# A change to a kernel

A Trainium2 kernel in raw Bass. Each change is traced through the code before it is run; then its result is given, and at the end why.

## The inputs

From the reference program:

~~~python
kernel_name = 'mk_perceiver_d2_seqx_r2_6d8007'
~~~

The reference program's inputs, by name, type and shape:

~~~text
x: float32 [32, 32, 512]
ctx_1024: float32 [32, 257, 512]
L0_xattn_Wq: float32 [512, 512]
L0_xattn_bq: float32 [512]
L0_xattn_Wk: float32 [512, 512]
L0_xattn_bk: float32 [512]
L0_xattn_Wv: float32 [512, 512]
L0_xattn_bv: float32 [512]
L0_attn_ln_gamma: float32 [512]
L0_attn_ln_beta: float32 [512]
L0_attn_w_qkv: float32 [3072, 512]
L0_attn_w_out: float32 [512, 1024]
L0_attn_b_out: float32 [512]
L0_ffn_gate_w: float32 [16, 512]
L0_ffn_gate_bias: float32 [16]
L0_ffn_w1: float32 [16, 256, 512]
L0_ffn_w2: float32 [16, 512, 256]
L0_ffn_w3: float32 [16, 256, 512]
L0_ffn_ws1: float32 [256, 512]
L0_ffn_ws2: float32 [512, 256]
L0_ffn_ws3: float32 [256, 512]
L1_xattn_W_Q: float32 [512, 512]
L1_xattn_b_Q: float32 [512]
L1_xattn_W_K: float32 [512, 512]
L1_xattn_b_K: float32 [512]
L1_xattn_W_V: float32 [512, 512]
L1_xattn_b_V: float32 [512]
L1_xattn_W_O: float32 [512, 512]
L1_xattn_b_O: float32 [512]
L1_attn_wq: float32 [512, 64]
L1_attn_wk: float32 [512, 64]
L1_attn_wv: float32 [512, 64]
L1_attn_fcq_w: float32 [64, 1024]
L1_attn_fcq_b: float32 [1024]
L1_attn_fck_w: float32 [64, 1024]
L1_attn_fck_b: float32 [1024]
L1_attn_fcv_w: float32 [64, 1024]
L1_attn_fcv_b: float32 [1024]
L1_attn_fco_w: float32 [1024, 512]
L1_attn_fco_b: float32 [512]
L1_ffn_w12: float32 [8, 2048, 512]
L1_ffn_w3: float32 [8, 512, 1024]
L1_ffn_gate_w: float32 [8, 512]
~~~

## The kernel

This version passes the check below. Parts that the changes do not touch are left out, as marked.

~~~python
from contextlib import ExitStack
import numpy as np
import concourse.bass as bass
from concourse import mybir
F32 = mybir.dt.float32
F32R = mybir.dt.float32r
U32 = mybir.dt.uint32
ALU = mybir.AluOpType
ACT = mybir.ActivationFunctionType
AX_X = mybir.AxisListType.X
P = 128
B, NQ, D = 32, 32, 512
S = 257
SE = 258
T = B * NQ
NT = T // P
SEQ = P // NQ
# ... lines 18 to 20 left out
DH = 64
HH = 8
# ... lines 23 to 25 left out
XH, XD = 16, 32
# ... lines 27 to 34 left out
class Links:
    def __init__(self, engine, sem):
        self.engine, self.sem, self.done, self.turn, self.k, self.per = engine, sem, 0, 0, 0, 0
# ... lines 38 to 42 left out
    def link(self, instruction):
        instruction.then_inc(self.sem, 1)
        self.k += 1
        self.engine.wait_ge(self.sem, self.turn + (self.done + self.k))
# ... lines 47 to 49 left out
    def __init__(self, tensor, size, at=0):
        self.tensor, self.size, self.at = tensor, size, at
    def take(self, *shape):
        n = int(np.prod(shape))
        at, self.at = self.at, self.at + n + n % 2
        assert self.at <= self.size, ("arena", self.at, self.size)
        ap = self.tensor[:, at:at + n]
        if len(shape) > 1:
            names = "abcd"[:len(shape)]
            ap = ap.rearrange(f"p ({' '.join(names)}) -> p {' '.join(names)}", **dict(zip(names, shape)))
        return ap
def build(nc, d, out):
    with ExitStack() as ctx:
# ... lines 63 to 65 left out
        def sem(name):
            layer_sems.append(nc.alloc_semaphore(name=name))
            return layer_sems[-1]
# ... lines 69 to 92 left out
        ones, earlier = sb("ones", [P, P], F32R), sb("earlier", [P, P], F32R)
# ... lines 94 to 100 left out
        s_x, s_id = sem("x_loaded"), sem("ident_made")
# ... lines 102 to 119 left out
        def row_statistics(eng, sem_added, count, passed, n):
            eng.wait_ge(sem_added, count)
            eng.sem_inc(passed, 1)
            dve.bn_stats(stats[:, n, :], x[:, n, :])
        def layer_norm(tag, affine=None, ahead=None, rows=None):
# ... lines 125 to 130 left out
            s_gain, s_stats, s_mom, s_root = (sem(f"{tag}_{n}") for n in ("gain", "statistics", "moments", "root"))
            s_xn, s_turned, s_hi, s_lo, s_links = (sem(f"{tag}_{n}") for n in ("normed", "turned", "high", "low", "links"))
            s_rows = [sem(f"{tag}_rows_stored{u}") for u in range(L)] if rows is not None else None
            with nc.Block() as block:
                @block.sync
                def _(eng):
                    if ahead and rows is not None:
                        programs, loads, splits = ahead
                        programs[0](eng, loads)
                    if rows is not None:
                        for u in range(L):
                            eng.sem_inc(s_rows[u], 16)
                        with eng.Fori(0, NT // L) as i:
                            for u in range(L):
                                eng.wait_ge(s_xn, L * i + u + 1)
                                eng.dma_start(rows.rearrange("(t p) d -> t p d", p=P)[L * i + u],
# ... lines 147 to 152 left out
                    if ahead and rows is None:
# ... lines 154 to 161 left out
                def _(eng):
# ... lines 163 to 178 left out
                    def normalise(n, u, k):
                        eng.wait_ge(s_turned, n + 1)
                        if rows is not None:
# ... lines 182 to 193 left out
                    eng.sem_inc(s_lo, L)
# ... lines 195 to 207 left out
                def _(eng):
# ... lines 209 to 213 left out
                    def high_part(n, u):
                        eng.wait_ge(s_turned, n + 1 + L)
                        act.activation(xh[:, :, bass.ts(n, P)], chunks(banks[:, u, :]), ACT.Copy).then_inc(s_hi, 1)
# ... lines 217 to 228 left out
                def _(eng):
                    eng.sem_inc(s_turned, L)
# ... lines 231 to 239 left out
        def split_programs(tag, weights, staging):
            s_ld = [sem(f"{tag}_weight{k}") for k in range(len(weights))]
            s_hi = [sem(f"{tag}_high{k}") for k in range(len(weights))]
            s_w = [sem(f"{tag}_split{k}") for k in range(len(weights))]
# ... lines 244 to 249 left out
            def high(eng, which=range(len(weights))):
                for k in which:
                    eng.wait_ge(s_ld[k], 16)
                    act.activation(weights[k][0], staging[k % slots], ACT.Copy).then_inc(s_hi[k], 1)
# ... lines 254 to 261 left out
        def cross_one_head():
# ... lines 263 to 277 left out
            s_ctxT = [sem(f"xa_ctxT{j}") for j in range(SEQ)]
            s_sc, s_bk = sem("xa_scores"), sem("xa_bk_split")
# ... lines 280 to 285 left out
            s_b, s_mm, s_hi, s_out = sem("xa_biases"), sem("xa_product"), sem("xa_high"), sem("xa_taken")
# ... lines 287 to 289 left out
            with nc.Block() as block:
# ... lines 291 to 335 left out
                def _(eng):
                    for j, (h, kind, c) in enumerate(jobs):
# ... lines 338 to 340 left out
                        cols = slice(c * P, (c + 1) * P)
                        tok = slice(h * HALF, (h + 1) * HALF)
# ... lines 343 to 369 left out
            pt = [f.take(3, P) for _ in range(2)]
# ... lines 371 to 374 left out
            s_ctx = [sem(f"xa_ctx{j}") for j in range(SEQ)]
            s_passed, s_cl, s_own, s_last = (sem(f"xa_{n}") for n in ("passed", "last_rows", "own", "p_last"))
            (s_qg, s_bias, s_exp, s_tp, s_pt, s_pv, s_a, s_at, s_ah, s_al, s_o, s_x, s_links) = (
                sem(f"xa_{n}") for n in ("q_tile", "bias", "exp", "p_turned", "p_kept", "pv", "a_kept",
                                         "a_turned", "a_high", "a_low", "out", "x_added", "links"))
            with nc.Block() as block:
# ... lines 381 to 394 left out
                def _(eng):
                    pool.memset(own, 1.0).then_inc(s_own, 1)
                    eng.wait_ge(s_own, 1)
                    pool.affine_select(out=own, in_=own, compare_op=ALU.is_ge, fill=0.0, base=0,
                                       pattern=[[-NQ, SEQ]], channel_multiplier=1).then_inc(s_own, 1)
                    eng.wait_ge(s_own, 2)
                    pool.affine_select(out=own, in_=own, compare_op=ALU.is_gt, fill=0.0, base=NQ,
                                       pattern=[[NQ, SEQ]], channel_multiplier=-1).then_inc(s_own, 1)
                @block.scalar
                def _(eng):
                    def q_tile(n, u):
                        eng.wait_ge(s_sc, SEQ * n + SEQ)
                        act.activation(qg[u], qp[:, :, bass.ts(n, P)], ACT.Copy).then_inc(s_qg, 1)
# ... lines 408 to 411 left out
                    def a_high(n, u):
                        eng.wait_ge(s_at, n + 1)
                        act.activation(at[u][0], chunks(banks[:, 6, :]), ACT.Copy).then_inc(s_ah, 1)
                    eng.sem_inc(s_exp, LEAD)
# ... lines 416 to 427 left out
                def _(eng):
                    links = Links(eng, s_links)
                    eng.sem_inc(s_pt, LEAD)
                    eng.sem_inc(s_a, LEAD)
                    eng.sem_inc(s_al, 1)
                    eng.sem_inc(s_x, 1)
                    def softmax_top(n, u):
                        eng.wait_ge(s_sc, SEQ * n + 3 * SEQ)
                        links.link(dve.reduce_max(mx[:, u:u + 1], banks[:, u, 0:S], AX_X))
                        sh = shift[:, bass.ds(n, 1)]
                        links.link(dve.tensor_tensor(top[:, u:u + 1], mx[:, u:u + 1], sh, ALU.add))
                        dve.tensor_scalar(bias[:, u:u + 1], top[:, u:u + 1], sh, -scale, ALU.subtract,
# ... lines 440 to 443 left out
                    def keep_p(n, u):
                        eng.wait_ge(s_tp, n + 1)
                        dve.reciprocal(rinv[:, u:u + 1], rs[:, u:u + 1])
                        dve.tensor_copy(pt[u][:, 0:2, :], banks[:, 2 + u, 0:2 * P].rearrange("p (k t) -> p k t", k=2))
                        dve.tensor_copy(pt[u][0:SEQ, 2, :], banks[0:SEQ, 2 + u, 2 * P:3 * P]).then_inc(s_pt, 1)
# ... lines 449 to 455 left out
                    def add(n, u):
# ... lines 457 to 459 left out
                        row_statistics(eng, s_x, n + 2, s_passed, n)
# ... lines 461 to 487 left out
                def _(eng):
                    eng.sem_inc(s_sc, 2 * SEQ)
                    eng.sem_inc(s_pv, SEQ)
                    def scores(n, u):
                        eng.wait_ge(s_qg, n + 1)
                        eng.wait_ge(s_exp, n + 1)
                        for j in range(SEQ):
                            eng.wait_ge(s_ctxT[j], 16 * n + 16)
                            for c in range(DC):
                                ins = pe.matmul(banks[NQ * j:NQ * j + NQ, u, 0:S], qg[u][:, c, NQ * j:NQ * j + NQ],
# ... lines 498 to 505 left out
                    def p_ctx(n, u):
# ... lines 507 to 509 left out
                        pe.matmul(banks[:, 4 + u, :], pt[u][0:SEQ, 2, :], cl[0:SEQ, :], start=True, stop=False)
                        for j in range(SEQ):
                            eng.wait_ge(s_ctx[j], 16 * n + 16)
                            for k in range(2):
                                ins = pe.matmul(banks[NQ * j:NQ * j + NQ, 4 + u, :],
                                                pt[u][:, k, NQ * j:NQ * j + NQ], cn[j][:, k, :],
# ... lines 516 to 548 left out
        def self_attention(tag, low_rank):
            scale = float(DH) ** -0.5
            HD = HH * DH
# ... lines 552 to 554 left out
            zero_off = [f.take(HH, P) for _ in range(2)]
            mask, ss = f.take(HH, NQ), [f.take(HH, NQ) for _ in range(2)]
# ... lines 557 to 562 left out
            s_c = sem(f"{tag}_constants")
            s_cl = sem(f"{tag}_constant_loads")
            pb = zero_off
            first_half = half_weights(tag, low_rank, 0, HD, EC, f1, r1, rqk, rv)
            if low_rank:
# ... lines 568 to 572 left out
                s_mm, s_hi, s_lo = sem(f"{tag}0_product"), sem(f"{tag}0_high"), sem(f"{tag}0_low")
# ... lines 574 to 584 left out
            def constants(eng):
                for u in range(2):
                    pool.memset(pb[u], 0.0)
                if not low_rank:
# ... lines 589 to 591 left out
                    for j in range(SEQ):
                        eng.wait_ge(s_c, j + 1)
                        m = mask[NQ * j:NQ * j + NQ]
                        pool.affine_select(out=m, in_=m, compare_op=ALU.is_ge, fill=0.0, base=0,
                                           pattern=[[0, HH], [-1, NQ]], channel_multiplier=1).then_inc(s_c, 1)
                    eng.wait_ge(s_c, SEQ + 1)
            if low_rank:
              with nc.Block() as block:
# ... lines 600 to 608 left out
                def _(eng):
                    for j, (h, k) in enumerate(jobs):
                        eng.wait_ge(s_mm, j + 1)
                        own = slice(0, DH if k else P)
                        act.activation((rqk, rv)[k][0][own, h * HALF:(h + 1) * HALF], banks[own, j, :],
                                       ACT.Copy).then_inc(s_hi, 1)
# ... lines 615 to 617 left out
                def _(eng):
                    for j, (h, k) in enumerate(jobs):
                        eng.wait_ge(s_hi, j + 1)
                        tok, own = slice(h * HALF, (h + 1) * HALF), slice(0, DH if k else P)
# ... lines 622 to 627 left out
                def _(eng):
                    eng.wait_ge(s_w[0], 1)
                    for j, (h, k) in enumerate(jobs):
                        tok = slice(h * HALF, (h + 1) * HALF)
# ... lines 632 to 636 left out
            for hh, (buffers, programs) in enumerate((first_half, second_half)):
                half_of_heads(tag, low_rank, hh, scale, HD, EC, bo, pb, mask, ss, bqc, bkc, rqk, rv, buffers,
                              programs, second_half[1] if hh == 0 else None, constant_loads, constants)
        def half_weights(tag, low_rank, hh, HD, EC, f1, r1, rqk, rv):
# ... lines 641 to 644 left out
            heads = slice(hh * HD, (hh + 1) * HD)
# ... lines 646 to 651 left out
                wqk = (r.take(HD), r.take(HD))
                weights = [(*wqk, d["L1_attn_fcqk"][:, heads]), (*wv, d["L1_attn_fcv"][:, heads]),
                           (*wo, d["L1_attn_fco_w"][heads, :].rearrange("(c p) n -> p c n", p=P))]
                staging = [tail[:, 0, :], tail[:, 1, :], staging[1]]
                w = (wqk, wqk, wv, wo)
            else:
                wv, r2 = (r.take(DC, HD), r.take(DC, HD)), r.at
                wk, wq = ((r.take(DC, HD), r.take(DC, HD)) for _ in range(2))
                qkv, inner = d["L0_attn_w_qkvT"], 2 * HD
                def part(k):
                    return qkv[:, k * inner + hh * HD:k * inner + (hh + 1) * HD].rearrange("(c p) n -> p c n", p=P)
                weights = [(*wq, part(0)), (*wk, part(1)), (*wv, part(2)),
                           (*wo, d["L0_attn_w_outT"][heads, :].rearrange("(c p) n -> p c n", p=P))]
                w = (wq, wk, wv, wo)
            if hh == 0:
                programs = split_programs(name, weights, staging)
            else:
                programs = (split_programs(name, weights[:1], staging[:1]),
                            split_programs(name + "r", weights[1:], staging[1:]))
            return (qt, kt, f2, r2, w), programs
        def half_of_heads(tag, low_rank, hh, scale, HD, EC, bo, pb, mask, ss, bqc, bkc, rqk, rv, buffers, programs,
                          following, constant_loads, constants):
            name = f"{tag}{hh + 1}"
            heads = slice(hh * HD, (hh + 1) * HD)
            qt, kt, f2, r2, (wq, wk, wv, wo) = buffers
            wqk = wq
            s_w = programs[3] if hh == 0 else programs[0][3] + programs[1][3]
            s_mm, s_out = sem(f"{name}_qk_product"), sem(f"{name}_qk_taken")
            jobs = [(k, e, h) for k in range(2) for e in range(EC) for h in range(NHALF)]
            NB = 4
            with nc.Block() as block:
                rest = ((2,) if low_rank else (1, 2, 3)) if hh == 0 else None
                @block.sync
                def _(eng):
                    if hh:
                        programs[1][0](eng)
                    elif not low_rank:
                        programs[0](eng, (3,))
                        constant_loads(eng)
                @block.gpsimd
                def _(eng):
                    if hh:
                        programs[1][2](eng)
                    else:
                        if not low_rank:
                            constants(eng)
                        programs[2](eng, rest)
                @block.scalar
                def _(eng):
                    if hh:
                        programs[1][1](eng)
                    else:
                        programs[1](eng, rest)
                @block.vector
                def _(eng):
                    for j, (k, e, h) in enumerate(jobs):
                        eng.wait_ge(s_mm, j + 1)
                        dst = (qt, kt)[k][:, e, h * HALF:(h + 1) * HALF]
                        if low_rank:
                            b = (bqc, bkc)[k][:, hh * EC + e:hh * EC + e + 1]
                            ins = dve.tensor_scalar(dst, banks[:, j % NB, :], b, None, ALU.add)
                        else:
                            ins = dve.tensor_copy(dst, banks[:, j % NB, :])
                        ins.then_inc(s_out, 1)
                @block.tensor
                def _(eng):
                    for j, (k, e, h) in enumerate(jobs):
                        if j >= NB:
                            eng.wait_ge(s_out, j - NB + 1)
                        cols, tok = slice(e * P, (e + 1) * P), slice(h * HALF, (h + 1) * HALF)
                        eng.wait_ge(s_w[0 if low_rank else k], 1)
                        if low_rank:
                            rows = slice(DH * k, DH * k + DH)
                            ins = mm3(banks[:, j % NB, :], wqk[0][rows, cols], wqk[1][rows, cols],
                                      rqk[0][rows, tok], rqk[1][rows, tok])
                        else:
                            w = (wq, wk)[k]
                            for c in range(DC):
                                ins = mm3(banks[:, j % NB, :], w[0][:, c, cols], w[1][:, c, cols], xh[:, c, tok],
                                          xl[:, c, tok], c == 0, c == DC - 1)
# ... lines 732 to 745 stand in the diff
                    before(i)
                    for u in range(2):
                        step(2 * i + u, u)
                    after()
                for n in range(NT - 4, NT):
                    step(n, n % 2)
            def there(n):
                return not isinstance(n, int) or n < NT
            with nc.Block() as block:
                if hh == 0:
                    @block.sync
                    def _(eng):
                        following[0][0](eng)
                @block.gpsimd
                def _(eng):
                    def x_tile(n, u):
                        eng.wait_ge(s_v, n + 1)
                        eng.wait_ge(s_w[0], 1)
                        for part in range(2):
                            if low_rank:
                                ins = pool.tensor_copy(xg[u][part], src[part][:, bass.ts(n, P)])
                            else:
                                ins = pool.tensor_copy(xg[u][part], src[part][:, :, bass.ts(n, P)])
                        ins.then_inc(s_g, 1)
                        if hh == 0:
                            pool.tensor_tensor(x[:, n, :], x[:, n, :], bo, ALU.add).then_inc(s_xb, 1)
                    x_tile(0, 0)
                    x_tile(1, 1)
                    if hh == 0:
                        following[0][2](eng)
                    with pool.Fori(0, NT // 2 - 1) as i:
                        for u in range(2):
                            x_tile(2 * i + u + 2, u)
                @block.scalar
                def _(eng):
                    def qk_tile(n, u):
                        eng.wait_ge(s_s, n + 1)
                        act.activation(qg[u], qt[:, :, bass.ts(n, P)], ACT.Copy)
                        act.activation(kg[u], kt[:, :, bass.ts(n, P)], ACT.Copy).then_inc(s_qk, 1)
                    def exps(n, u):
                        eng.wait_ge(s_sh, n + 1)
                        act.activation(ex[u], sh[u], ACT.Exp, scale=scale).then_inc(s_ex, 1)
                    def keep_v(n, u):
                        eng.wait_ge(s_v, n + 1 + LEAD)
                        eng.wait_ge(s_o, n + 1)
                        act.activation(vg[u], chunks(banks[:, 4 * u, :]), ACT.Copy).then_inc(s_vg, 1)
                    def o_high(n, u):
                        eng.wait_ge(s_o, n + 1 + LEAD)
                        act.activation(ot[u][0], chunks(banks[:, 4 * u + 3, :]), ACT.Copy).then_inc(s_oh, 1)
                    def step(n, u):
                        o_high(n, u)
                        if there(n + 1):
                            keep_v(n + 1, 1 - u)
                        if there(n + 2):
# ... lines 800 to 809 stand in the diff
                        following[0][1](eng)
                    all_steps(act, step)
                @block.vector
                def _(eng):
                    links = Links(eng, s_links)
                    eng.sem_inc(s_xa, LEAD)
                    def shifted(n, u):
                        bs = banks[:, 4 * u + 1:4 * u + 3, 0:EC * NQ].rearrange("p k (h t) -> p k h t", h=EC)
                        def by_bank(ap):
                            return ap.rearrange("p (k h) t -> p k h t", k=2)
                        eng.wait_ge(s_s, n + 1 + LEAD)
                        eng.sem_inc(s_passed, 1)
                        tops = mx[:, u, :].rearrange("p (k h) -> p k h", k=2)
                        if low_rank:
                            source = bs
                        else:
                            source = by_bank(ss[u])
                            links.link(dve.copy_predicated(source, by_bank(mask).bitcast(U32), bs))
                        links.link(dve.reduce_max(tops, source, AX_X))
                        dve.tensor_tensor(by_bank(sh[u]), source, tops.unsqueeze(3).to_broadcast([P, 2, EC, NQ]),
                                          ALU.subtract).then_inc(s_sh, 1)
                    def o_low(n, u):
                        eng.wait_ge(s_oh, n + 1)
                        dve.tensor_tensor(ot[u][1], chunks(banks[:, 4 * u + 3, :]), ot[u][0].bitcast(F32),
                                          ALU.subtract).then_inc(s_ol, 1)
                    def turned(n, u):
                        eng.wait_ge(s_ex, n + 1)
                        links.link(dve.reduce_sum(sums[:, u, :], ex[u], AX_X))
# ... lines 838 to 847 stand in the diff
                            eng.wait_ge(s_xb, n + 1)
                        dve.tensor_tensor(x[:, n, :], banks[:, 4 * u, :], x[:, n, :], ALU.add).then_inc(s_xa, 1)
                        if hh:
                            row_statistics(eng, s_xa, n + 1 + LEAD, s_passed, n)
                    STEPS = 4 if low_rank else 5
                    def step(n, u):
                        o_low(n, u)
                        if there(n + 2):
                            shifted(n + 2, u)
                            turned(n + 2, u)
                        add(n, u)
                    links.enter(0, 2 * STEPS)
                    for n in range(2):
                        shifted(n, n)
                        turned(n, n)
                    links.leave(1)
                    all_steps(dve, step, lambda i: links.enter(i, 2 * STEPS), lambda: links.leave(NT // 2 - 2))
                @block.tensor
                def _(eng):
                    eng.sem_inc(s_s, LEAD)
                    eng.sem_inc(s_v, LEAD)
                    eng.sem_inc(s_o, LEAD)
                    def scores(n, u):
                        eng.wait_ge(s_qk, n + 1)
                        eng.sem_inc(s_began, 1)
                        for c in range(EC):
                            for j in range(SEQ):
                                own = slice(NQ * j, NQ * j + NQ)
                                for k in range(2):
                                    rows = slice(DH * k, DH * k + DH)
                                    ins = pe.matmul(banks[own, 4 * u + 1 + k, c * NQ:(c + 1) * NQ],
                                                    qg[u][rows, c, own], kg[u][rows, c, own], start=True, stop=True)
                        ins.then_inc(s_s, 1)
                    def values(n, u):
                        eng.wait_ge(s_g, n + 1)
                        eng.wait_ge(s_xa, n + 1)
                        if low_rank:
                            ins = mm3(banks[:, 4 * u, :], xg[u][0][0:DH + 1], xg[u][1][0:DH + 1], wv[0][0:DH + 1], wv[1][0:DH + 1])
                        else:
                            for c in range(DC):
                                ins = mm3(banks[:, 4 * u, :], xg[u][0][:, c, :], xg[u][1][:, c, :], wv[0][:, c, :],
                                          wv[1][:, c, :], c == 0, c == DC - 1)
                        ins.then_inc(s_v, 1)
                    def p_v(n, u):
                        eng.wait_ge(s_vg, n + 1)
                        eng.wait_ge(s_pb, n + 1)
                        for h in range(HH):
                            rows = slice(DH * (h % 2), DH * (h % 2) + DH)
                            v = vg[u].rearrange("p c t -> p (c t)")
                            ins = pe.matmul(banks[rows, 4 * u + 3, (h // 2) * P:(h // 2 + 1) * P],
                                            v[:, h * DH:(h + 1) * DH], pb[u][:, (h % 2) * 4 + h // 2, :],
                                            start=True, stop=True)
                        ins.then_inc(s_o, 1)
                    def output(n, u):
                        eng.wait_ge(s_ol, n + 1)
                        for c in range(EC):
                            ins = mm3(banks[:, 4 * u, :], ot[u][0][:, c, :], ot[u][1][:, c, :], wo[0][:, c, :],
                                      wo[1][:, c, :], c == 0, c == EC - 1)
                        ins.then_inc(s_y, 1)
                    def step(n, u):
                        p_v(n, u)
                        if there(n + 2):
                            scores(n + 2, u)
                        if there(n + 1):
                            values(n + 1, 1 - u)
                        output(n, u)
                    scores(0, 0)
                    scores(1, 1)
                    values(0, 0)
                    all_steps(pe, step)
        class Plan:
            def __init__(self, layer):
                self.layer, self.experts, self.choices = layer, (E0, E1)[layer], (K0, K1)[layer]
                self.routed = (self.choices * T + self.experts * (CAP - 1)) // CAP
                self.shared = layer == 0
                self.kinds = self.choices + self.shared
                self.tiles = self.routed + (T // CAP if self.shared else 0)
                self.units = (I0, I1)[layer] // P
                f = Area(fa, F_SIZE)
                self.slot = f.take(self.kinds, NT)
                self.weight = f.take(self.kinds, NT)
                self.token = f.take(2 * self.tiles)
                self.expert = f.take(self.tiles)
                self.at = f.at
        def routing(tag, plan, norm):
            layer, E, K = plan.layer, plan.experts, plan.choices
            KN, H = plan.kinds * NT, 2 * plan.tiles
            f = Area(fa, F_SIZE, plan.at)
            gate, gbias = f.take(DC, P), f.take(E)
            logits = f.take(T)
            lg, sc, sel, t1 = (f.take(NT, E) for _ in range(4))
            r = Area(ra, R_SIZE)
            gate_high, gate_low, kept = r.take(DC, P), r.take(DC, P), r.take(NT, E)
            gt, eq = f.take(NT, E, E), f.take(NT, E, E)
            tri = f.take(E, E)
            gm, gk = f.take(NT, G0), f.take(NT, G0)
            mx, sm, rank = f.take(NT), f.take(NT), f.take(NT, E)
            before, end, first_slot = f.take(E), f.take(E), f.take(NT, E)
            need = [f.take(E) for _ in range(T // CAP)]
            choice_slot, choice_weight = f.take(plan.kinds, NT, E), f.take(plan.kinds, NT, E)
            slot, group, place, bits = (f.take(plan.kinds, NT) for _ in range(4))
            from_zero, ids = f.take(P), f.take(NT)
            in_block, in_place = r.take(KN, H), r.take(KN, P)
            tile_end, tile_expert = f.take(plan.tiles, E), f.take(plan.tiles)
            s_ld, s_tri, s_clear, s_gate, s_mm, s_act, s_in, s_kept, s_spread, s_links = (
                sem(f"{tag}_{n}") for n in ("gate", "earlier", "cleared", "gate_split", "products", "activated", "shifted",
                                            "kept", "spread", "links"))
            def compare(links, v, n, dst):
                a4, b4 = gt[:, :, 0:n, 0:n], eq[:, :, 0:n, 0:n]
                if n == E:
                    a4, b4 = gt, eq
                other = v.unsqueeze(2).to_broadcast([P, NT, n, n])
                own = v.unsqueeze(3).to_broadcast([P, NT, n, n])
                dve.tensor_tensor(a4, other, own, ALU.is_gt)
                links.link(dve.tensor_tensor(b4, other, own, ALU.is_equal))
                links.link(dve.tensor_tensor(b4, b4, tri[:, 0:n, 0:n].unsqueeze(1).to_broadcast([P, NT, n, n]),
                                             ALU.mult))
                links.link(dve.tensor_tensor(a4, a4, b4, ALU.add))
                links.link(dve.reduce_sum(dst, a4, AX_X))
            def load_gate(eng, _):
                if layer == 0:
                    eng.dma_start(gbias, d["L0_ffn_gate_bias"].partition_broadcast(P)).then_inc(s_ld, 16)
                eng.wait_ge(s_clear, 1)
                eng.dma_start(gate[:, :, 0:E], d["L0_ffn_gateT" if layer == 0 else "L1_ffn_gateT"]
                              .rearrange("(c p) e -> p c e", p=P)).then_inc(s_ld, 16)
            def gate_highs(eng, which):
                if which:
                    eng.wait_ge(s_ld, 32 if layer == 0 else 16)
                    act.activation(gate_high, gate, ACT.Copy).then_inc(s_gate, 1)
# ... lines 977 to 987 left out
            layer_norm(norm, ahead=((load_gate, gate_highs, gate_lows), (0,), (0,)), rows=normed_dram)
            with nc.Block() as block:
                @block.scalar
                def _(eng):
                    eng.wait_ge(s_mm, 1)
                    act.activation(logits[0:E].rearrange("e (h t) -> e h t", h=NHALF), banks[0:E, 4:4 + NHALF, :],
                                   ACT.Copy).then_inc(s_act, 1)
# ... lines 995 to 1002 left out
                def _(eng):
# ... lines 1004 to 1061 left out
                    for k in range(plan.kinds):
                        own = slice(k * NT, (k + 1) * NT)
# ... lines 1064 to 1081 left out
                def _(eng):
                    eng.wait_ge(s_gate, 2)
                    for h in range(NHALF):
                        tok = slice(h * HALF, (h + 1) * HALF)
# ... lines 1086 to 1108 left out
        def experts(tag, plan, w, to=None):
# ... lines 1110 to 1120 left out
            s_ld = [sem(f"{tag}_loaded{b}") for b in range(W)]
            s_rows = [gather_sem(f"{tag}_rows{u}") for u in range(2)]
            s_stored = [sem(f"{tag}_stored{u}") for u in range(2)]
            (s_wh, s_wp, s_wd, s_h, s_sg, s_hf, s_hh, s_hl, s_y, s_kept, s_ids, s_passed, s_turned, s_xh, s_xl) = (
                sem(f"{tag}_{n}") for n in ("w_high", "w_low_pool", "w_low_vector", "h_products", "silu", "h", "h_high",
                                            "h_low", "y", "y_kept", "ids", "passed", "turned", "x_high", "x_low"))
# ... lines 1127 to 1141 left out
            if plan.shared:
                s_got += [sem(f"{tag}_shared_y_rows{m}") for m in range(2)]
            s_links = sem(f"{tag}_sum_links")
# ... lines 1145 to 1172 left out
            def there(n, limit):
                return not isinstance(n, int) or n < limit
# ... lines 1175 to 1180 left out
            with nc.Block() as block:
                @block.sync
                def _(eng):
# ... lines 1184 to 1197 left out
                    if to is not None:
                        s_out = sem("x_stored")
                        for half in range(2):
                            eng.wait_ge(s_links, (half + 1) * plan.choices)
                            own = slice(half * QUARTER, (half + 1) * QUARTER)
# ... lines 1203 to 1205 left out
                def _(eng):
                    def gather(j, u):
                        eng.wait_ge(s_turned, j + 1)
                        eng.sem_inc(s_passed, 1)
                        pool.tensor_copy(ids[u].bitcast(U32), plan.token.bitcast(U32)[:, bass.ts(j, 2)]).then_inc(s_ids, 1)
                        eng.wait_ge(s_ids, j + 1)
                        eng.sem_inc(s_passed, 1)
# ... lines 1213 to 1219 left out
                    eng.sem_inc(s_wp, W)
# ... lines 1221 to 1225 left out
                    def tile(j, u, i):
                        for q in range(U):
                            if there(U * j + q + W - 1, POOL_UNITS):
                                weights_low(U * j + q + (W - 1), (U * u + q + W - 1) % W)
                            if q == TURN and there(j + 3, TILES):
# ... lines 1231 to 1241 left out
                def _(eng):
                    def weights_high(n, b, k):
                        eng.wait_ge(s_ld[b], 16 * k + 16)
                        eng.wait_ge(s_y, n + 1)
                        act.activation(wh[b], st[b], ACT.Copy).then_inc(s_wh, 1)
                    def rows_high(j, u):
                        eng.wait_ge(s_turned, j + 1 + LEAD)
                        act.activation(gh[u].rearrange("p c (s t) -> p s c t", s=2),
                                       banks[:, XB:XB + 2, :].rearrange("p s (c t) -> p s c t", c=DC),
                                       ACT.Copy).then_inc(s_xh, 1)
                    def keep_y(j, u, i):
                        eng.wait_ge(s_y, U * j + W)
                        eng.wait_ge(s_stored[1 - u], 16 * (i + u))
                        act.activation(ys[1 - u], banks[:, YB:YB + 2, :], ACT.Copy).then_inc(s_kept, 1)
# ... lines 1256 to 1258 left out
                    def hidden(n, b):
# ... lines 1260 to 1263 left out
                        act.activation(hh_[b], hf[b], ACT.Copy).then_inc(s_hh, 1)
                    eng.sem_inc(s_kept, 1)
                    for u in range(2):
                        eng.sem_inc(s_stored[u], 16)
# ... lines 1268 to 1271 left out
                    def tile(j, u, i):
                        for q in range(U):
# ... lines 1274 to 1277 left out
                            if q == TURN and there(j + 1, TILES):
                                rows_high(j + 1, 1 - u)
                            if there(n + W - 1, total):
# ... lines 1281 to 1286 left out
                def _(eng):
                    def weights_low(n, b):
                        eng.wait_ge(s_wh, n + 1)
                        if not there(n, POOL_UNITS):
# ... lines 1291 to 1295 left out
                    def rows_low(j, u):
                        eng.wait_ge(s_xh, j + 1)
                        for s in range(2):
                            cols = slice(s * P, (s + 1) * P)
# ... lines 1300 to 1302 left out
                    eng.sem_inc(s_wd, W)
                    eng.sem_inc(s_hf, LEAD)
                    eng.sem_inc(s_xl, 1)
# ... lines 1306 to 1309 left out
                    def tile(j, u, i):
                        for q in range(U):
# ... lines 1312 to 1316 left out
                            if q == TURN and there(j + 1, TILES):
                                rows_low(j + 1, 1 - u)
                            if there(n + W - 1, total):
# ... lines 1320 to 1328 left out
                def _(eng):
                    eng.sem_inc(s_y, W)
                    eng.sem_inc(s_turned, LEAD)
                    def turn(j, u, i):
                        eng.wait_ge(s_rows[u], 32 * i + 32)
                        eng.wait_ge(s_xl, j + 1)
                        for s in range(2):
                            for c in range(DC):
                                cols = slice(c * P, (c + 1) * P)
                                ins = pe.transpose(banks[:, XB + s, cols], xt[u][:, s, cols], ident[:])
                        ins.then_inc(s_turned, 1)
                    def up(n, j, u, q, b):
# ... lines 1341 to 1344 left out
                        for k in range(2):
                            for c in range(DC):
                                cols = slice(c * P, (c + 1) * P)
# ... lines 1348 to 1350 left out
                    def down(n, j, q, b):
# ... lines 1352 to 1355 left out
                        for s in range(2):
                            cols = slice(s * P, (s + 1) * P)
# ... lines 1358 to 1360 left out
                    def tile(j, u, i):
                        for q in range(U):
                            n = U * j + q
                            if q == TURN and there(j + 1, TILES):
# ... lines 1365 to 1367 left out
                            elif there(j + 1, TILES):
# ... lines 1369 to 1373 left out
        def cross_heads():
# ... lines 1375 to 1378 left out
            own, spread, diag, v_last = f.take(4), f.take(P), f.take(NQ), f.take(DC, B)
            qg = [f.take(DC, NQ) for _ in range(2)]
# ... lines 1381 to 1391 left out
            s_b, s_mm, s_out = sem("xb_biases"), sem("xb_product"), sem("xb_taken")
            s_zero, s_own = sem("xb_zeros"), sem("xb_own_heads")
            s_ld = [sem(f"xb_ctx{u}") for u in range(2)]
# ... lines 1395 to 1397 left out
            with nc.Block() as block:
# ... lines 1399 to 1445 left out
                def _(eng):
                    eng.wait_ge(s_w[0], 1)
                    for j, job in enumerate(jobs):
# ... lines 1449 to 1457 left out
                        else:
                            e, h = job
                            cols, tok = slice(e * P, (e + 1) * P), slice(h * HALF, (h + 1) * HALF)
# ... lines 1461 to 1467 left out
            p_last = [f.take(DC, NQ) for _ in range(2)]
            o_last = f.take(DC, NQ)
            pr = [f.take(DC, SE) for _ in range(2)]
            pt, ot = f.take(2, D), f.take(DC, P)
# ... lines 1472 to 1474 left out
            s_norm, s_pl, s_bc, s_ol1 = (sem(f"xb_{n}") for n in ("normed", "p_last", "p_last_spread", "o_last"))
            (s_ch, s_cl, s_kp, s_vp, s_k, s_v, s_qb, s_sc, s_bias, s_ex, s_rinv, s_pn, s_t, s_ta, s_td, s_pv,
             s_o, s_oh, s_ol, s_y, s_x, s_links) = (
                sem(f"xb_{n}") for n in (
# ... lines 1479 to 1481 left out
            s_passed, s_began = sem("xb_passed"), sem("xb_scores_began")
            SC = 2
            T0, T1 = 6, 7
            with nc.Block() as block:
# ... lines 1486 to 1493 left out
                def _(eng):
                    eng.sem_inc(s_cl, LEAD)
# ... lines 1496 to 1498 left out
                    def step(m, u, after):
                        eng.wait_ge(s_sc, m + 1)
                        pool.tensor_copy(qg[u], qt[:, :, bass.ts(m, NQ)]).then_inc(s_qb, 1)
# ... lines 1502 to 1508 left out
                        eng.sem_inc(s_norm, 1)
                        shape = [P, DC, NQ]
# ... lines 1511 to 1520 left out
                def _(eng):
                    def ctx_high(half, n, u):
# ... lines 1523 to 1525 left out
                        act.activation(cx[u][0], stg[u], ACT.Copy).then_inc(s_ch, 1)
# ... lines 1527 to 1539 left out
                    def keep_p(n):
                        eng.wait_ge(s_t, 2 * n + 1)
                        act.activation(pt[:, 0, :], banks[:, T0, :], ACT.Copy).then_inc(s_ta, 1)
# ... lines 1543 to 1551 left out
                    def tile_out(g):
                        eng.wait_ge(s_o, SEQ * g + (SEQ + 1))
                        eng.wait_ge(s_y, g + 1)
                        act.activation(oh, ot, ACT.Copy).then_inc(s_oh, 1)
                    eng.sem_inc(s_ta, 1)
# ... lines 1557 to 1568 left out
                def _(eng):
# ... lines 1570 to 1583 left out
                    def step(g, j, after):
# ... lines 1585 to 1588 left out
                        dve.tensor_copy(pt[:, 1, :], banks[:, T1, :]).then_inc(s_td, 1)
                        eng.wait_ge(s_bc, n + 1)
                        dve.tensor_tensor(o_last, banks[:, 0, 0:P].rearrange("p (c q) -> p c q", c=DC),
                                          v_last[:, :, bass.ds(n, 1)].to_broadcast([P, DC, NQ]), ALU.mult).then_inc(s_ol1, 1)
# ... lines 1593 to 1597 left out
                        eng.sem_inc(s_passed, 1)
                        o = chunks(banks[:, T1, :])
                        for h in range(4):
                            rows = slice(XD * h, XD * h + XD)
                            ins = dve.tensor_tensor(ot[rows, :, NQ * j:NQ * j + NQ], o[rows, :, rows], o_last[rows], ALU.add)
                        ins.then_inc(s_o, 1)
                    def tile_out(g):
# ... lines 1605 to 1609 left out
                        row_statistics(eng, s_x, g + 2, s_passed, g)
                    eng.sem_inc(s_x, 1)
                    eng.sem_inc(s_o, 1)
                    eng.sem_inc(s_ol1, 1)
# ... lines 1614 to 1626 left out
                def _(eng):
                    eng.sem_inc(s_vp, 2)
                    eng.sem_inc(s_y, 1)
                    eng.sem_inc(s_sc, LEAD)
                    eng.sem_inc(s_pv, LEAD)
                    def keys_values(m, u, before=None):
# ... lines 1633 to 1636 left out
                        for e in range(DC):
                            if e >= 2:
                                eng.wait_ge(s_k, DC * m + (e - 1))
                            cols = slice(e * P, (e + 1) * P)
# ... lines 1641 to 1646 left out
                        for k in range(2):
                            eng.wait_ge(s_k, DC * m + (k + 3))
                            for c in range(DC):
                                rows = slice(k * P, (k + 1) * P)
                                ins = mm3(banks[:, k, :], cx[u][0][:, c, rows], cx[u][1][:, c, rows], wv[0][:, c, :],
                                          wv[1][:, c, :], c == 0, c == DC - 1)
                            ins.then_inc(s_vp, 1)
                    def scores(m, u):
# ... lines 1655 to 1658 left out
                        eng.sem_inc(s_began, 1)
                        for c in range(DC):
                            out = slice(XD * c, XD * c + XD)
                            for i in range(DC):
                                rows = slice(XD * i, XD * i + XD)
                                ins = pe.matmul(banks[out, SC + i, 0:S], qg[u][rows, c, :], kt[u][rows, c, 0:S], start=True,
# ... lines 1665 to 1682 left out
                    def p_v(g, j):
# ... lines 1684 to 1687 left out
                        for c in range(DC):
                            cols = slice(c * P, (c + 1) * P)
                            for k in range(2):
                                ins = pe.matmul(banks[:, T1, cols], v[u][:, k, cols], pt[:, k, cols], start=k == 0,
# ... lines 1692 to 1739 left out
        if stage != "F":
            s_out = sem("x_stored")
# ... lines 1742 to 1746 left out
def layouts(i):
# ... lines 1748 to 1755 left out
    a = {
# ... lines 1757 to 1770 left out
        "L1_attn_fcv": np.concatenate([i["L1_attn_fcv_w"], i["L1_attn_fcv_b"][None], np.zeros((DH - 1, 2 * HH * DH), np.float32)]),
# ... lines 1772 to 1786 left out
def kernel(**inputs):
# ... lines 1788 to 1796 left out
    return r.results[0]["out_x"].reshape(B, NQ, D)
~~~

## The check

Each version is built for the chip and then run in the instruction-level simulator with its race detector on. The run must end, and the outputs must be finite and agree with the reference within bounds. A version can fail by a data race, a semaphore race, a deadlock, NaN or inf, wrong values, a read of memory that it has not written, or a refusal by the build. The simulator fills memory that was never written with NaN and refuses most reads of bytes that still belong to an earlier tile.

## Change 1, to the kernel above

~~~diff
--- before.py
+++ after.py
@@ -732,14 +732,15 @@
                         ins.then_inc(s_mm, 1)
             f, r = Area(fa, F_SIZE, f2), Area(ra, R_SIZE, r2)
             qg, kg, vg = ([f.take(EC, P) for _ in range(2)] for _ in range(3))
-            sh, ex = ([f.take(HH, NQ) for _ in range(2)] for _ in range(2))
+            sh, ex, pt = ([f.take(HH, NQ) for _ in range(2)] for _ in range(3))
             mx, sums, rinv = (f.take(2, HH) for _ in range(3))
             xg = [(r.take(P), r.take(P)) if low_rank else (r.take(DC, P), r.take(DC, P)) for _ in range(2)]
             ot = [(r.take(EC, P), r.take(EC, P)) for _ in range(2)]
             (s_g, s_v, s_vg, s_s, s_sh, s_ex, s_pb, s_o, s_oh, s_ol, s_y, s_xa, s_links) = (
                 sem(f"{name}_{n}") for n in ("tile", "v", "v_kept", "scores", "shifted", "exp", "p_turned", "o",
                                              "o_high", "o_low", "out", "x_added", "links"))
-            s_passed, s_qk, s_xb, s_began = (sem(f"{name}_{n}") for n in ("passed", "qk_tile", "x_biased", "scores_began"))
+            s_passed, s_qk, s_xb, s_began, s_tr = (
+                sem(f"{name}_{n}") for n in ("passed", "qk_tile", "x_biased", "scores_began", "p_compact"))
             src = rv if low_rank else (xh, xl)
             def all_steps(engine, step, before=lambda i: None, after=lambda: None):
                 with engine.Fori(0, NT // 2 - 2) as i:
@@ -800,10 +801,20 @@
                             exps(n + 2, u)
                         if there(n + 3):
                             qk_tile(n + 3, 1 - u)
+                        if there(n + 2):
+                            blocks(n + 2, u)
+                    def blocks(n, u):
+                        eng.wait_ge(s_tr, n + 1)
+                        for j in range(SEQ):
+                            rows = slice(NQ * j, NQ * j + NQ)
+                            ins = act.activation(pb[u][rows, :, rows], pt[u][rows], ACT.Copy)
+                        ins.then_inc(s_pb, 1)
                     qk_tile(0, 0)
                     qk_tile(1, 1)
                     exps(0, 0)
                     exps(1, 1)
+                    blocks(0, 0)
+                    blocks(1, 1)
                     keep_v(0, 0)
                     qk_tile(2, 0)
                     if hh == 0:
@@ -838,10 +849,7 @@
                         links.link(dve.reciprocal(rinv[:, u, :], sums[:, u, :]))
                         links.link(dve.tensor_tensor(ex[u], ex[u], rinv[:, u, :].unsqueeze(2).to_broadcast([P, HH, NQ]),
                                                      ALU.mult))
-                        for j in range(SEQ):
-                            rows = slice(NQ * j, NQ * j + NQ)
-                            ins = dve.transpose(pb[u][rows, :, rows], ex[u][rows])
-                        ins.then_inc(s_pb, 1)
+                        dve.transpose(pt[u].rearrange("p h t -> p (h t)"), ex[u].rearrange("p h t -> p (h t)")).then_inc(s_tr, 1)
                     def add(n, u):
                         eng.wait_ge(s_y, n + 1)
                         if hh == 0:
~~~

### Trace

**Step 1. The diff, hunk by hunk.**
- Hunk 1: adds two buffers `pt[0]`, `pt[1]` of shape [128, HH, NQ] = [128, 8, 32] from arena `f`, ahead of `mx, sums, rinv`, and one semaphore `s_tr`.
- Hunk 2 (ScalarE): adds `blocks(n, u)`. It waits on `s_tr`, copies `pt[u][rows]` into `pb[u][rows, :, rows]` four times and increments `s_pb`. It is called in the prologue for tiles 0 and 1, and in `step` for tile n + 2.
- Hunk 3 (VectorE): in `turned`, four transposes into `pb[u]` that incremented `s_pb` become one transpose of `ex[u]` into `pt[u]` that increments `s_tr`.

Constants: T = 1024, NT = 8, SEQ = 4, HH = 8. The hardware loop runs `Fori(0, 2)`, tiles 0 to 3, and tiles 4 to 7 are unrolled. `LEAD` is defined in lines left out. The printed uses fix it: `exps(n)` and `scores(n + 2, u)` alternate on two slots, and `o_high` waits on `s_o >= n + 1 + LEAD` after `eng.sem_inc(s_o, LEAD)`, so that wait means `p_v(n)` is complete whatever the value.

**Step 2. Space.** `pt` adds 2 × 256 elements, 2 KiB a partition in fp32, and one semaphore for each half of heads. `F_SIZE` and `f2` are in lines left out, so the total cannot be formed. `take` moves `self.at` forward, so `pt` overlaps no other buffer taken from arena `f` in this block.

**Step 3. The values of the single transpose.** The Trainium skill, page "VectorE: DVE Perf Modes", says the VectorE transpose turns 32×32 blocks independently. The new operands are [128, 256], both multiples of 32, both in SBUF, both starting at partition 0. Block (j, h) covers partitions 32j to 32j + 31 and columns 32h to 32h + 31, which is `ex[u][rows, h, :]` for sequence j. Its transpose lands in `pt[u][rows, h, :]`. The old code placed that block at `pb[u][rows, h, rows]`, and `blocks` copies it there: shapes [32, 8, 32] on both sides, start partitions 0, 32, 64, 96 equal for input and output. The off-diagonal zeros of `pool.memset(pb[u], 0.0)` are untouched. All 256 columns of `pt[u]` on all partitions are written before any read, so the values agree with the old ones.

**Step 4. Counts on `s_tr` and `s_pb`.** `turned` runs for tiles 0, 1 in the prologue and n + 2 for n = 0 to 5, eight increments of `s_tr`. In steps 6 and 7 `there(8)` and `there(9)` are false. `blocks` runs for the same eight tiles and waits for 1 to 8. It gives `s_pb` eight increments, and `p_v(n)` waits for `s_pb >= n + 1`, 1 to 8. Each semaphore has one incrementing engine. The new transpose is not passed to `links.link`, nor were the old ones, so `STEPS` stays right: reduce_max, reduce_sum, reciprocal and multiply make 4, `copy_predicated` makes 5.

**Step 5. Can the new waits close a cycle?** Prologue: `blocks(0)` needs `turned(0)`, which needs `exps(0)`, issued earlier on ScalarE. `blocks(1)` needs `turned(1)`, after `shifted(1)` and `exps(1)`, also earlier. VectorE needs nothing later from ScalarE there, and `scores(0)`, `scores(1)` need only `qk_tile(0)`, `qk_tile(1)`.

Step n: `blocks(n + 2)` needs `turned(n + 2)`. Ahead of it VectorE runs `add(n - 1)`, `o_low(n)` and `shifted(n + 2)`. These need `output(n - 1)` (and for `hh == 0` also Pool's `x_tile(n - 1)`), `o_high(n)` and `scores(n + 2)`. The last needs `qk_tile(n + 2)`, issued in ScalarE step n − 1, or in the prologue for tile 2. `p_v(n)` needs `blocks(n)` from step n − 2. Every need points backwards in ScalarE's program, so the chain ends.

**Step 6. `pb[u]` overwritten while TensorE reads it?** `blocks(n + 2, u)` writes the slot that `p_v(n, u)` reads. At the head of the same step, `o_high(n, u)` holds `eng.wait_ge(s_o, n + 1 + LEAD)`. `s_o` is incremented by the last matmul of `p_v(n)`, and the Trainium skill, page "PSUM — Partial Sum Buffer", says matmuls complete in program order. For n = 0 this guards `blocks(2, 0)`, for n = 5 `blocks(7, 1)`. The read side is guarded by `s_pb`, on the last of four copies, as it was on the last of four transposes. The memset stands in `constants`, run in an earlier block.

**Step 7. `pt[u]` overwritten while ScalarE reads it?** `turned(n + 2, u)` writes the slot that `blocks(n, u)` read. The chain on completions: the last copy of `blocks(n)` increments `s_pb`, `p_v(n)` waits on it and increments `s_o`, `o_high(n)` waits and increments `s_oh`, and `o_low(n)` holds `eng.wait_ge(s_oh, n + 1)` before `turned(n + 2)` in VectorE's step. With n = 0: `s_pb` 1, `s_oh` 1, then `turned(2, 0)`. With n = 5: `s_pb` 6, `s_oh` 6, then `turned(7, 1)`. This suspicion closes on that wait.

**Step 8. `ex[u]` and the increment that moved.** The transpose reads `ex[u]` after the linked multiply, whose wait is in `link`. `exps(n + 2, u)` later overwrites `ex[u]`. The old guard ran through `s_pb`. Now `blocks(n)` itself waits on `s_tr >= n + 1` on ScalarE, two steps before `exps(n + 2)`, which orders the write after the transpose completes.

**Step 9. Neighbours and the pace of increments.** On ScalarE `blocks` follows `qk_tile(n + 3)` and precedes `o_high(n + 1)`; they touch `qg`, `kg`, `ot`, bank 4u + 3, none shared with `pb` or `pt`, and `blocks` touches no PSUM. The passing code adds `s_passed` and `s_began` increments after some waits, which suggests that a producer must not run past a pending wait unordered. For `s_pb`: after `wait_ge(s_pb, n + 1)` TensorE increments `s_o`, which `o_high(n)` takes before `blocks(n + 2)`. Increment n + 2, from `blocks(n + 1)`, is unordered with that wait, but it comes from the same engine after increment n + 1, so the threshold is always met by the same instruction. `s_tr` is alike: one producer, and `blocks(n)` increments `s_pb` after its wait. In the loop `n + 3` is formed from the loop register as for `s_sh`. The Trainium skill does not say how many registers such waits consume.

**Step 10. Weighing.** No printed line yields a fault. The riskiest new access is the write of `pt[u]` by `turned(n + 2)` against the reads of `blocks(n)`, closed by `eng.wait_ge(s_oh, n + 1)` in `o_low`. Next is the write of `pb[u]`, closed by the `s_o` wait in `o_high`. The 2 KiB of arena and the two extra semaphores per layer cannot be summed from the printed lines. The forecast is a pass.

Verdict before the run: it passes the check (chance of passing: 82 in 100).

### Result

The version passed the check. It also gave the right result on a Trainium2 chip.

## Why change 1 passed

A near version failed with a data race:

~~~text
RaceCondition: Serialization hazard (Pool instruction with Q7 core 4 reading SBUF partitions 64-79 then Pool instruction with Q7 core 0 reading SBUF partitions 64-79): the earlier instruction is Pool instruction #37 and engine Pool is only synchronized with Pool instructions through #31 when the current instruction issues; two Q7 cores both reading, or both writing, the same 16 SBUF partitions at the same time can corrupt data and hang the Pool engine (seen on trn2 hardware). Make the Pool engine wait for the earlier instruction's completion before it issues the current one.
Earlier instruction:
[cut]
~~~

From that version to this one (the hunks that bear on the fault; 2 others are left out):

~~~diff
--- before.py
+++ after.py
@@ -772,15 +771,6 @@
                         if hh == 0:
                             pool.tensor_tensor(x[:, n, :], x[:, n, :], bo, ALU.add).then_inc(s_xb, 1)
-                    def blocks(n, u):
-                        eng.wait_ge(s_tr, n + 1)
-                        eng.sem_inc(s_blocks, 1)
-                        for j in range(2, SEQ):
-                            rows = slice(NQ * j, NQ * j + NQ)
-                            ins = pool.tensor_copy(pb[u][rows, :, rows], pt[u][rows])
-                        ins.then_inc(s_pp, 1)
                     x_tile(0, 0)
                     x_tile(1, 1)
-                    blocks(0, 0)
-                    blocks(1, 1)
                     if hh == 0:
                         following[0][2](eng)
@@ -788,5 +778,4 @@
                         for u in range(2):
                             x_tile(2 * i + u + 2, u)
-                            blocks(2 * i + u + 2, u)
                 @block.scalar
                 def _(eng):
@@ -817,5 +806,5 @@
                     def blocks(n, u):
                         eng.wait_ge(s_tr, n + 1)
-                        for j in range(2):
+                        for j in range(SEQ):
                             rows = slice(NQ * j, NQ * j + NQ)
                             ins = act.activation(pb[u][rows, :, rows], pt[u][rows], ACT.Copy)
~~~

The change holds through two reuse chains and its choice of engine. `pt[u]` is rewritten by `turned(n + 2)` only after `eng.wait_ge(s_oh, n + 1)` in `o_low`, which descends from `s_pb` on the last copy of `blocks(n)`. `pb[u]` is rewritten by `blocks(n + 2)` only after `eng.wait_ge(s_o, n + 1 + LEAD)` in `o_high`.

The engine is fixed by `for j in range(SEQ)` around `act.activation(pb[u][rows, :, rows], pt[u][rows], ACT.Copy)`: all four blocks stay on ScalarE. The near version gave j = 2 and 3 to `pool.tensor_copy(pb[u][rows, :, rows], pt[u][rows])`. For j = 2 the operand starts at partition 64, and Q7 cores count from the operand's start partition, so core 0 reads partitions 64-79. The earlier instruction reads them with core 4, which fits a start at partition 0, likely one in the preceding `x_tile`.

The rule comes from the message: two cores reading the same 16 partitions at once can corrupt data and hang the engine, so the later instruction must wait for the earlier one's completion. That `blocks` waited only on `s_tr`, a VectorE semaphore. The Trainium skill's "GPSIMD Engine Reference" states that consecutive Pool instructions are no barrier between cores. In the passing version the operands in `x_tile` all start at partition 0, so each core keeps its own partitions.

The trace in hindsight. Steps 6 and 7 decided it, with the waits on `s_o` and `s_oh`. Step 10 rested on left-out lines in "the two extra semaphores per layer": `s_tr` is allocated once per call of `half_of_heads`, two per `self_attention` call, which is the same count only if each layer makes one such call, and those calls are left out. Step 2 rested on left-out `F_SIZE` and `f2`. Step 1 says that the printed uses fix `LEAD` but derives no value; the wait in `o_high` means `p_v(n)` is complete for any value. Step 9 guessed the purpose of `s_passed` and `s_began`. The result settles arena space, semaphore count, registers and the pace of `s_pb` and `s_tr`.

To carry over. When copies of a partition slice move to another engine, trace both reuse chains, that of the new buffer and that of the buffer it is copied to, to completion waits.
